# A change to a kernel

A Trainium2 kernel in raw Bass. Each change is traced through the code before it is run; then its result is given, and at the end why.

## The inputs

The reference program's inputs, by name, type and shape:

~~~text
L0_attn_embeddings: float32 [8, 512, 128]
L0_attn_Wq: float32 [16, 128, 8]
L0_attn_bq: float32 [16, 8]
L0_attn_Wk: float32 [16, 128, 8]
L0_attn_bk: float32 [16, 8]
L0_attn_Wv: float32 [16, 128, 8]
L0_attn_bv: float32 [16, 8]
L0_attn_Wo: float32 [128, 128]
L0_attn_bo: float32 [128]
L0_ffn_gate_w: float32 [8, 128]
L0_ffn_gate_b: float32 [8]
L0_ffn_w1: float32 [8, 128, 176]
L0_ffn_b1: float32 [8, 176]
L0_ffn_w3: float32 [8, 128, 176]
L0_ffn_b3: float32 [8, 176]
L0_ffn_w2: float32 [8, 176, 128]
L0_ffn_b2: float32 [8, 128]
L0_ffn_sw1: float32 [128, 176]
L0_ffn_sb1: float32 [176]
L0_ffn_sw3: float32 [128, 176]
L0_ffn_sb3: float32 [176]
L0_ffn_sw2: float32 [176, 128]
L0_ffn_sb2: float32 [128]
L0_c: float32 [8, 128]
L0_wmod: float32 [128, 768]
L1_attn_W_qkv: float32 [128, 384]
L1_attn_b_qkv: float32 [384]
L1_attn_W_proj: float32 [128, 128]
L1_attn_b_proj: float32 [128]
L1_ffn_W_fc: float32 [512, 128]
L1_ffn_W_proj: float32 [128, 512]
L1_c: float32 [8, 128]
L1_wmod: float32 [128, 768]
~~~

## The kernel

This version passes the check below. Parts that the changes do not touch are left out, as marked.

~~~python
from contextlib import ExitStack
import concourse.bass as bass
from concourse import mybir
F32 = mybir.dt.float32
F32R = mybir.dt.float32r
BF16 = mybir.dt.bfloat16
U32 = mybir.dt.uint32
ALU = mybir.AluOpType
ACT = mybir.ActivationFunctionType
AX = mybir.AxisListType
P = 128
NBATCH, SEQ, D = 8, 512, 128
HEADS, DK = 16, 8
TILES = SEQ // P
GROUP = 4
GROUPS = HEADS // GROUP
# ... lines 17 to 23 left out
HPAD = HTILES * P
# ... lines 25 to 43 left out
    at, where = 0, {}
# ... lines 45 to 61 left out
def semaphores(nc, ctx, phase, names):
    return {n: ctx.enter_context(nc.semaphore(f"{phase}_{n}")) for n in names.split()}
# ... lines 64 to 67 left out
def setup_phase(nc, dram, sb):
    x, ident = sb["x"], sb["ident"]
    with ExitStack() as ctx:
        def tile(name, shape, dt=F32):
            return ctx.enter_context(nc.sbuf_tensor(name, shape, dt))
# ... lines 73 to 80 left out
        ps = ctx.enter_context(nc.psum_tensor("setup_ps", [P, 3, 512], F32))
        fb = ctx.enter_context(nc.psum_tensor("setup_front", [P, 4, 512], F32))
        s = semaphores(nc, ctx, "su", "c x0 wmod columns load zero ident tanh sil mm mods scaled chain vp bop")
        front = sb["at"][0]
        s["apart"] = sb["apart"]
        block = ctx.enter_context(nc.Block())
        @block.sync
        def _(sp):
            sp.dma_start(cT[:], dram["c"]).then_inc(s["c"], 16)
            sp.dma_start(x[:, 0:SEQ].rearrange("p (t d) -> p t d", t=TILES),
                         dram["x"][0].rearrange("(t p) d -> p t d", p=P)).then_inc(s["x0"], 16)
            sp.dma_start(wmod[:], dram["wmod"]).then_inc(s["wmod"], 16)
            sp.dma_start(sb["columns"][:], dram["columns"]).then_inc(s["columns"], 16)
            front_rows(sp, dram, sb, 0, 0, front["const"])
            for name in ("maskq", "maskk"):
                sp.dma_start(sb[name][:], dram[name]).then_inc(front["const"], 16)
            sp.dma_start(x[:, SEQ:2 * SEQ].rearrange("p (t d) -> p t d", t=TILES),
                         dram["x"][1].rearrange("(t p) d -> p t d", p=P)).then_inc(sb["x1"], 16)
            sp.dma_start(sb["rows"][:], dram["rows"].partition_broadcast(P)).then_inc(s["load"], 16)
# ... lines 100 to 169 left out
        def _(v):
# ... lines 171 to 209 left out
            v.wait_ge(front["p1"], 1)
            v.tensor_copy(parts["k1"][:], full[:]).then_inc(front["p1"], 1)
            v.wait_ge(front["p1"], 2)
            v.wait_ge(front["p2"], 1)
            v.tensor_tensor(parts["k2"][:], full[:], parts["k1"][:], ALU.subtract).then_inc(front["p2"], 1)
# ... lines 215 to 225 left out
def finish_gather(sp, sb, s, b):
    sp.wait_ge(s["oev"], GROUPS * (b + 1))
    if b > 0:
        sp.wait_ge(s["ctx"], b)
    sp.dma_start(sb["den"][:], sb["Oev"][DENS::VW, :, :]).then_inc(s["compact"], 16)
    sp.dma_start(sb["ctxN"][:], sb["Oev"][0::VW // DK, :, :]).then_inc(s["gath"], 16)
def finish_recip(v, sb, s, b):
    v.wait_ge(s["compact"], 16 * (b + 1))
    if b > 0:
        v.wait_ge(s["rdram"], 16 * b)
    v.reciprocal(sb["rden"][:], sb["den"][:]).then_inc(s["rden"], 1)
def finish_spread(sp, sb, s, b):
    sp.wait_ge(s["rden"], b + 1)
    if b > 0:
        sp.wait_ge(s["dden"], 16 * GROUP * b)
    sp.dma_start(sb["rdram"], sb["rden"][:]).then_inc(s["rdram"], 16)
    sp.wait_ge(s["rdram"], 16 * (b + 1))
    for i in range(GROUP):
        sp.dma_start(sb["denB"][DK * GROUPS * i:DK * GROUPS * (i + 1), :],
                     sb["rdram"][GROUPS * i:GROUPS * (i + 1), :].unsqueeze(0).to_broadcast([DK, GROUPS, SEQ]))\
          .then_inc(s["dden"], 16)
def finish_context(v, sb, s, b):
    v.wait_ge(s["gath"], 16 * (b + 1))
    v.wait_ge(s["dden"], 16 * GROUP * (b + 1))
    v.tensor_tensor(sb["ctxT"][:], sb["ctxN"][:], sb["denB"][:], ALU.mult).then_inc(s["ctx"], 1)
def finish_weights(p, sb, s, layer, b):
    if b > 0:
        p.wait_ge(s["xup"], b)
    gate = sb[f"gateA{layer}"]
    p.tensor_tensor(sb["wog"][:], sb[f"wo{layer}"], gate[:, b, :], ALU.mult).then_inc(s["wog"], 1)
    p.tensor_tensor(sb["brow"][:], sb["bopB"][:, layer, :], gate[:, b, :], ALU.mult).then_inc(s["brow"], 1)
    p.wait_ge(s["brow"], b + 1)
    xb = sb["x"][:, b * SEQ:(b + 1) * SEQ].rearrange("p (t d) -> p t d", t=TILES)
    p.tensor_tensor(xb, xb, both(sb["brow"][:], TILES), ALU.add).then_inc(s["wog"], 1)
def finish_project(pe, sb, s, b, bank):
    pe.wait_ge(s["ctx"], b + 1)
    pe.wait_ge(s["wog"], 2 * (b + 1))
    for t in range(TILES):
        last = pe.matmul(bank[:, t * P:(t + 1) * P], sb["ctxT"][:, t * P:(t + 1) * P], sb["wog"][:],
                         start=True, stop=True)
    return last
def finish_add(v, sb, s, b, bank):
    xb = sb["x"][:, b * SEQ:(b + 1) * SEQ]
    v.tensor_tensor(xb, xb, bank, ALU.add).then_inc(s["xup"], 1)
# ... lines 270 to 314 left out
def front_v(nc, sb, s, n, src):
    nc.scalar.activation(sb["VP"][:, n % 2, :, :, 0::VW // DK], src.rearrange("p (t h d) -> p t h d", t=TILES, h=HEADS),
                         ACT.Copy).then_inc(s["s_read"], 1)
def front_split(p, sb, s, which, n):
# ... lines 319 to 322 left out
    p.tensor_scalar(parts[f"{which}1"][:], full[:], 1.0, 0.0, ALU.mult, ALU.add).then_inc(s["p1"], 1)
    p.wait_ge(s["p1"], k)
    p.tensor_tensor(parts[f"{which}2"][:], full[:], parts[f"{which}1"][:], ALU.subtract).then_inc(s["p2"], 1)
def front_rows(sp, dram, sb, layer, half, sem):
    for r in range(2):
        sp.dma_start(sb["QP"][6 + r::DK, half], dram[f"spareq{layer}"][r]).then_inc(sem, 16)
        sp.dma_start(sb["KP"][6 + r::DK, half], dram[f"sparek{layer}"][r]).then_inc(sem, 16)
def front_stack(sp, sb, s, which, n, read):
    k = 2 * n + (1 + which)
    for part in range(3):
        if part == 0:
            sp.wait_ge(s["s_read"], read)
        elif part == 1:
            sp.wait_ge(s["p1"], k)
        else:
            sp.wait_ge(s["p2"], k)
# ... lines 339 to 342 left out
def lead_scores(pe, sb, s, m, out):
    G, t = divmod(m, 2 * TILES)
# ... lines 345 to 356 left out
def lead_reduce(v, sb, s, m, src):
    G, t = divmod(m, 2 * TILES)
    v.wait_ge(s["m_fill"], m + 1)
    v.tensor_reduce(sb["mx"][:, G % 2, :, t % 2, t // 2], src, AX.X, ALU.max).then_inc(s["m_read"], 1)
def group_shifts(p, sb, s, G, shift):
    top = sb["mx"][:, G % 2].rearrange("p c a t -> p (c a t)")
    nm32, nmx = sb["nm32"], sb["nmx"]
    p.tensor_scalar(nm32[:, G % 2, :], top, -1.0, shift, ALU.mult, ALU.add)
    p.tensor_scalar(nmx[:, G % 2, 0, :], top, -1.0, shift, ALU.mult, ALU.add).then_inc(s["nm0"], 1)
    p.wait_ge(s["nm0"], G + 1)
    p.tensor_tensor(nmx[:, G % 2, 1, :], nm32[:, G % 2, :], nmx[:, G % 2, 0, :], ALU.subtract).then_inc(s["nmx"], 1)
def group_rows(sp, sb, s, G):
    b, g = divmod(G, GROUPS)
# ... lines 370 to 372 left out
def scaled_values(p, sb, s, n, read):
    p.wait_ge(s["s_read"], read)
    cols = sb["VD"][:, n % 2, :, :, 0::VW // DK]
    p.tensor_tensor(cols, sb["VP"][:, n % 2, 0:TILES - 1, :, 0::VW // DK],
                    sb["decay"][:].unsqueeze(1).unsqueeze(3).to_broadcast([P, TILES - 1, HEADS, DK]),
                    ALU.mult).then_inc(s["vd"], 1)
def attention_phase(nc, dram, sb, layer):
    causal = layer == 0
    ph = f"at{layer}"
    VP, Oev = sb["VP"], sb["Oev"]
    QP, KP, idb = sb["QP"], sb["KP"], sb["idb"]
    with ExitStack() as ctx:
        def tile(name, shape, dt=F32):
            return ctx.enter_context(nc.sbuf_tensor(f"{ph}_{name}", shape, dt))
        if causal:
            E0 = tile("E0", [P, 2, GROUP, SEQ])
            E13 = tile("E13", [P, 2, GROUP, SEQ])
            E2 = tile("E2", [P, 2, 2, SEQ])
            maskq, maskk = sb["maskq"], sb["maskk"]
        else:
            E = tile("E", [P, TILES, GROUP, SEQ])
            VD, factor, decay = sb["VD"], sb["factor"], sb["decay"]
        mx, nm32, nmx, nrow = (sb[n] for n in ("mx", "nm32", "nmx", "nrow"))
        def bank(name, n=1):
            return ctx.enter_context(nc.psum_tensor(f"{ph}_{name}", [P, n, 512], F32))
        Mb, Sb, Ob = bank("Mb", 4), bank("Sb", 3), bank("Ob")
        s = sb["attention"] = sb["at"][layer]
        ex, spk = sb["ex"], sb["sp"]
        pk = [s["stackedq"], s["stackedk"]]
        mrow = [s[f"rows{g}"] for g in range(GROUPS)]
        block = ctx.enter_context(nc.Block())
        last_b = NBATCH - 1
        ALLG = NBATCH * GROUPS
        BPG = 6 if causal else 8
        LEAD = 11 if causal else LEAD1
        START = -LEAD if causal else 0
        BPB = BPG * GROUPS
        BEATS = BPB * NBATCH
# ... lines 411 to 417 stand in the diff
        NCH = sum(len(c) for c in CHUNKS.values())
        OEV_AT = max(CHUNKS)
        END = BEATS + OEV_AT - BPG + 1
        NEXT_FILLS = {(6, 16): "eln", (6, 20): "elog", (7, 10): "erw"} if causal else {(6, 20): "sln"}
        EARLY = {-2: "ln", 1: "q", 4: "k"} if causal else {0: "ln", 3: "q", 6: "k"}
        FIRST = 2
        UNITS = 3 if causal else 4
        UNIT_OF = {0: 0, 1: 1, 3: 1, 2: 2} if causal else {0: 0, 1: 1, 2: 2, 3: 3}
        CH_DONE = (2, 4, 5) if causal else (2, 4, 6, 8)
        def slots_S(beat):
            if not 0 <= beat < BEATS:
                return []
            G, t = divmod(beat, BPG)
            if causal and t >= 4:
                return [("exp", G, t, t - 4)]
            return [("exp", G, t, 0), ("exp", G, t, 1)]
        def fills(beat):
            out = []
            if (beat + 4) % BPG == 0 and 0 <= (beat + 4) // BPG < ALLG:
                out.append(("max", (beat + 4) // BPG))
            n, at = divmod(beat, BPB)
            if beat in EARLY:
                out.append((EARLY[beat], 1))
            for name, when, lead in (("ln", LN_AT, 2), ("q", Q_AT, 2), ("k", K_AT, 2), ("v", V_AT, 1)):
                if at == when and (FIRST if lead == 2 else 1) <= n + lead <= last_b:
                    out.append((name, n + lead))
            if (n, at) in NEXT_FILLS:
                out.append((NEXT_FILLS[(n, at)], 0))
            return out
        def chunks(beat):
            return [(beat - off) // BPG for off in CHUNKS if (beat - off) % BPG == 0 and 0 <= (beat - off) // BPG < ALLG], \
                   [off for off in CHUNKS if (beat - off) % BPG == 0 and 0 <= (beat - off) // BPG < ALLG]
        def out_of(beat):
            n, at = divmod(beat, BPB)
            return n - 1 if at == OUT_AT and 1 <= n <= last_b else None
        def m_of(beat):
            m = beat + LEAD
            return divmod(m, BPG) if 0 <= m < BPG * ALLG else None
# ... lines 456 to 458 left out
        if not causal:
            s_slot[("max", 0)] = len(s_slot)
            for m in range(LEAD):
                m_slot[("max",) + divmod(m, BPG)] = m
        for beat in range(START, END):
            for name in slots_S(beat) + fills(beat):
                s_slot[name] = len(s_slot)
            if m_of(beat) is not None:
                m_slot[("max",) + m_of(beat)] = len(m_slot)
            if out_of(beat) is not None:
                m_slot[("out", out_of(beat))] = len(m_slot)
        def done_S(b):
            G = GROUPS * (b + 1) - 1
            return s_slot[("exp", G, BPG - 1, 1)] + 1
        @block.tensor
        def _(pe):
# ... lines 475 to 491 left out
            def max_T(G):
                out = open_S(("max", G))
                pe.wait_ge(s["nmx"], G + 1)
                pe.transpose(out[0:32, 0:P // 2].bitcast(BF16), nmx[:, G % 2].rearrange("p a c -> p (a c)"),
                             idb[:]).then_inc(s["s_fill"], 1)
            def max_score(G, t):
                b, g = divmod(G, GROUPS)
# ... lines 499 to 532 left out
                            last = piece(c, a, qt, a * w, False)
                last.then_inc(s["m_fill"], 1)
            def key_score(G, t, c):
                b, g = divmod(G, GROUPS)
                if t == 0 and c == 0:
                    pe.wait_ge(mrow[g], 32 * (b + 1))
                out = open_S(("exp", G, t, c))
                p0 = ROWS_H * c
                def piece(a, kt, q0, at):
                    return pe.matmul(out[:, at:at + SEQ - q0], KP[p0:p0 + ROWS_H, b % 2, 2 * g + a, kt * P:(kt + 1) * P],
                                     QP[p0:p0 + ROWS_H, b % 2, 2 * g + a, q0:SEQ], start=True, stop=True)
                if not causal:
                    last = piece(t % 2, t // 2, 0, 0)
                elif t < 2:
                    last = piece(t, 0, 0, 0)
                elif t < 4:
                    piece(t - 2, 1, P, 0)
                    last = piece(t - 2, 3, 3 * P, 3 * P)
                else:
                    for a in range(2):
                        last = piece(a, 2, 2 * P, 2 * P * a)
                last.then_inc(s["s_fill"], 1)
            def weights_of(b, G, kt, i, lo):
                h = GROUP * (G % GROUPS) + i
                if not causal and lo >= (kt + 1) * P:
                    return VD[:, b % 2, kt, h, :]
                return VP[:, b % 2, kt, h, :]
            def values(G, off):
                b = G // GROUPS
                for kt, lo, hi in CHUNKS[off]:
                    pe.wait_ge(s["diag"], UNITS * G + UNIT_OF[kt] + 1)
                    if kt == 0 and lo == 0:
                        if G > 0:
                            pe.wait_ge(s["oev"], G)
                        if G % GROUPS == 0:
                            pe.wait_ge(s["s_read"], s_slot[("v", b)] + 1)
                            if not causal:
                                pe.wait_ge(s["vd"], b + 1)
                    cut = (kt + 1) * P
                    spans = [(lo, cut), (cut, hi)] if not causal and lo < cut < hi else [(lo, hi)]
                    for q0, q1 in spans:
                        for i in range(GROUP):
                            if not causal:
                                moving = E[:, kt, i, q0:q1]
                            elif kt == 0:
                                moving = E0[:, G % 2, i, q0:q1]
                            elif kt == 1:
                                moving = E13[:, G % 2, i, q0 - P:q1 - P]
                            elif kt == 3:
                                moving = E13[:, G % 2, i, q0:q1]
                            else:
                                moving = E2[:, G % 2, i % 2, (i // 2 - 1) * 2 * P + q0:(i // 2 - 1) * 2 * P + q1]
                            last = pe.matmul(Ob[VW * i:VW * (i + 1), 0, q0:q1], weights_of(b, G, kt, i, q0), moving,
                                             start=(kt == 0 and q0 == 0), stop=False, skip_group_check=True)
                    last.then_inc(s["pv"], 1)
            def start_spikes():
                out = open_S(("sln", 0))
                pe.wait_ge(spk["norm"], 1)
                for t in range(TILES):
                    last = pe.transpose(out[:, t * P:(t + 1) * P], sb["xn"][:, t, :], sb["ident"][:])
                last.then_inc(s["s_fill"], 1)
            def start_experts(name):
                out = open_S((name, 0))
                if name == "eln":
                    pe.wait_ge(ex["norm"], 1)
                    for t in range(TILES):
                        last = pe.transpose(out[:, t * P:(t + 1) * P], sb["xn"][:, t, :], sb["ident"][:])
                elif name == "elog":
                    pe.wait_ge(s["s_read"], s_slot[("eln", 0)] + 1)
                    for t in range(TILES):
                        last = pe.matmul(out[:, t * EXPERTS:(t + 1) * EXPERTS], sb["hT"][:, t * P:(t + 1) * P],
                                         sb["gate_w"][:], start=True, stop=True)
                else:
                    pe.wait_ge(ex["ch"], ROUTE_STEPS)
                    for t in range(TILES):
                        last = pe.transpose(out[0:ALL_EXP, t * P:(t + 1) * P], sb["route"]["rw"][:, t, :], sb["ident"][:])
                last.then_inc(s["s_fill"], 1)
            def out_proj(b):
                out = open_M(("out", b))
                finish_project(pe, sb, s, b, out[:, 0, :]).then_inc(s["m_fill"], 1)
# ... lines 613 to 618 stand in the diff
                    values(G, off)
                for name in fills(beat):
                    if name[0] == "max":
                        max_T(name[1])
                    elif name[0] == "ln":
                        norm_T(name[1])
                    elif name[0][0] == "e":
                        start_experts(name[0])
                    elif name[0] == "sln":
# ... lines 628 to 635 stand in the diff
                n = s_slot[name]
                a.wait_ge(s["s_fill"], n + 1)
                return Sb[:, n % 3, :]
            def read_hT(n):
                src = filled(("ln", n))
                front_hT(nc, sb, s, layer, n, src)
            def read_qk(which, n):
                src = filled((which, n))
                if n > 0:
                    a.wait_ge(pk["qk".index(which)], 96 * n)
                front_qk(nc, sb, s, layer, which, src)
            def read_v(n):
                src = filled(("v", n))
                if n >= 2:
                    a.wait_ge(s["pv"], NCH * GROUPS * (n - 1))
                front_v(nc, sb, s, n, src)
            def shift_rows(G):
                src = filled(("max", G))
                if G >= 2:
                    a.wait_ge(mrow[(G - 2) % GROUPS], 32 * ((G - 2) // GROUPS + 1))
                nc.scalar.activation(nrow[:, G % 2, :], src[0:32, 0:P // 2].bitcast(BF16), ACT.Copy)\
                  .then_inc(s["s_read"], 1)
            def exp(G, t, c):
                src = filled(("exp", G, t, c))
                if not causal:
                    kt, a0 = t // 2, t % 2
                    if a0 == 0 and c == 0 and G > 0:
                        a.wait_ge(s["pv"], NCH * (G - 1) + CH_DONE[kt])
                    dst = E[:, kt, 2 * a0 + c, :]
                else:
                    if t % 2 == 0 and c == 0 and G > 1:
                        a.wait_ge(s["pv"], NCH * (G - 2) + CH_DONE[t // 2])
                    dst = (E0[:, G % 2, 2 * t + c, :] if t < 2 else
                           E13[:, G % 2, 2 * (t - 2) + c, :] if t < 4 else E2[:, G % 2, c, :])
                nc.scalar.activation(dst, src, ACT.Exp).then_inc(s["s_read"], 1)
            def start_spikes():
                src = filled(("sln", 0))
                nc.scalar.activation(sb["hT"][:], src, ACT.Identity, bias=sb["mods"][:, 1, 2, 0:1],
                                     scale=sb["mods"][:, 1, 3, 0:1]).then_inc(s["s_read"], 1)
            def start_experts(name):
                src = filled((name, 0))
                if name == "eln":
                    nc.scalar.activation(sb["hT"][:], src, ACT.Identity, bias=sb["mods"][:, 0, 2, 0:1],
                                         scale=sb["mods"][:, 0, 3, 0:1]).then_inc(s["s_read"], 1)
                elif name == "elog":
                    nc.scalar.activation(sb["route"]["raw"][:], src[:, 0:TILES * EXPERTS].rearrange("p (t e) -> p t e", t=TILES),
                                         ACT.Copy).then_inc(s["s_read"], 1)
                else:
                    a.wait_ge(ex["zero"], 1)
                    nc.scalar.activation(sb["hs"][RW_AT:RW_AT + ALL_EXP, 0, 1, :], src[0:ALL_EXP, :], ACT.Copy)\
                      .then_inc(s["s_read"], 1)
            def read_O(G):
                b, g = divmod(G, GROUPS)
                a.wait_ge(s["pv"], NCH * (G + 1))
                if g == 0 and b > 0:
                    a.wait_ge(s["gath"], 16 * b)
                    a.wait_ge(s["compact"], 16 * b)
                nc.scalar.activation(Oev[:, g, :], Ob[:, 0, :], ACT.Copy).then_inc(s["oev"], 1)
            for beat in range(START, END):
                for _, G, t, c in slots_S(beat):
                    exp(G, t, c)
# ... lines 697 to 702 stand in the diff
                if causal and divmod(beat, BPB) == (7, 1):
                    route_exp(nc, a, sb, ex, 0)
                for name in fills(beat):
                    if name[0] == "max":
                        shift_rows(name[1])
                    elif name[0] == "ln":
                        read_hT(name[1])
                    elif name[0] == "v":
                        read_v(name[1])
                    elif name[0][0] == "e":
                        start_experts(name[0])
                    elif name[0] == "sln":
                        start_spikes()
                    else:
                        read_qk(*name)
        @block.vector
        def _(v):
            def reduce_max(G, t):
                n = m_slot[("max", G, t)]
                v.wait_ge(s["m_fill"], n + 1)
                if t == 0 and G >= 2:
                    v.wait_ge(s["nmx"], G - 1)
                src = Mb[:, 2 * (n % 2):2 * (n % 2) + 2, :]
                if not causal:
                    v.tensor_reduce(mx[:, G % 2, :, t % 2, t // 2], src, AX.X, ALU.max).then_inc(s["m_read"], 1)
                elif t < 4:
                    qt = 3 - t // 2
                    v.tensor_reduce(mx[:, G % 2, :, t % 2, qt], src[:, :, 0:(qt + 1) * P], AX.X, ALU.max)\
                     .then_inc(s["m_read"], 1)
                else:
# ... lines 733 to 736 left out
            def add_out(b):
# ... lines 738 to 740 left out
                v.wait_ge(s["xup"], b + 1)
                v.sem_inc(s["m_read"], 1)
            for beat in range(START, END):
                if m_of(beat) is not None:
                    reduce_max(*m_of(beat))
                if out_of(beat) is not None:
                    add_out(out_of(beat))
                n, at = divmod(beat, BPB)
# ... lines 749 to 758 left out
                if causal and (n, at) == (4, 3):
                    v.wait_ge(sb["experts_loaded"], 48)
                    v.tensor_scalar(sb["hi"]["w1"][:], sb["w_raw"]["w1"][:], 1.0, None, ALU.mult).then_inc(ex["hi1"], 1)
                if causal and (n, at) == (4, 15):
                    v.wait_ge(ex["hi1"], 1)
                    v.tensor_tensor(sb["lo"]["w1"][:], sb["w_raw"]["w1"][:], sb["hi"]["w1"][:].bitcast(F32), ALU.subtract)\
                     .then_inc(ex["lo1"], 1)
                if causal and (n, at) == (5, 3):
                    v.wait_ge(ex["hi3"], 1)
                    v.tensor_tensor(sb["lo"]["w3"][:], sb["w_raw"]["w3"][:], sb["hi"]["w3"][:].bitcast(F32), ALU.subtract)
# ... lines 769 to 798 left out
        def _(p):
# ... lines 800 to 806 left out
            def shifts(G):
                p.wait_ge(s["m_read"], m_slot[("max", G, BPG - 1)] + 1)
# ... lines 809 to 813 left out
            def diagonal(G, u):
                if not causal:
                    p.wait_ge(s["s_read"], s_slot[("exp", G, 2 * u + 1, 1)] + 1)
                    g = G % GROUPS
                    blocks = E[:, u, :, u * P:(u + 1) * P]
                    p.tensor_tensor(blocks, blocks, factor[:, GROUP * g:GROUP * (g + 1), :], ALU.mult)\
                     .then_inc(s["diag"], 1)
                    return
                p.wait_ge(s["s_read"], s_slot[("exp", G, 2 * u + 1, 1)] + 1)
                if u == 0:
                    diags = (E0[:, G % 2, :, 0:P],)
                elif u == 1:
                    diags = (E13[:, G % 2, :, 0:P], E13[:, G % 2, :, SEQ - P:SEQ])
                else:
                    diags = (E2[:, G % 2].rearrange("p c (a q) -> p (c a) q", a=2)[:, :, 0:P],)
                for blocks in diags:
                    last = p.affine_select(out=blocks, in_=blocks, compare_op=ALU.is_ge, fill=0.0, base=0,
                                           pattern=[[0, GROUP], [1, P]], channel_multiplier=-1)
                last.then_inc(s["diag"], 1)
            for beat in range(START, END + 2):
                if beat >= 2 and (beat - 2) % 2 == 0:
                    G, t = divmod(beat - 2, BPG)
                    if G < ALLG:
                        diagonal(G, t // 2)
                n, at = divmod(beat, BPB)
                G, off = divmod(beat + LEAD - BPG, BPG)
                if off == 0 and 0 <= G < ALLG:
                    shifts(G)
                if causal and beat == -7:
                    front_powers(p, sb, s, 1)
                    normalise(1)
                if EARLY.get(beat) in ("q", "k"):
                    split(EARLY[beat], 1)
                if at == LN_AT - 4 and 2 <= n + 2 <= last_b:
# ... lines 848 to 854 stand in the diff
                if not causal and (n, at) in ((6, 13), (7, 3)):
                    spike_powers(p, sb, spk, n - 6)
                if causal and (n, at) == (6, 6):
                    p.memset(sb["hs"][:, :, 1, :], 0.0).then_inc(ex["zero"], 1)
                if causal and (n, at) == (6, 12):
                    expert_powers(p, sb, ex, 0)
                if causal and (n, at) == (6, 18):
                    p.wait_ge(s["s_read"], s_slot[("eln", 0)] + 1)
# ... lines 863 to 872 stand in the diff
                if n >= 2:
                    sp.wait_ge(s["s_fill"], done_S(n - 2))
                front_stack(sp, sb, s, which, n, s_slot[("qk"[which], n)] + 1)
            def send_rows(G):
                sp.wait_ge(s["s_read"], s_slot[("max", G)] + 1)
                group_rows(sp, sb, s, G)
            if causal:
                front_rows(sp, dram, sb, layer, 1, s["const2"])
                send_rows(0)
                sp.dma_start(sb["x"][:, 2 * SEQ:].rearrange("p (m d) -> p m d", d=D),
                             dram["x"][2:].rearrange("b (t p) d -> p (b t) d", p=P)).then_inc(sb["x_rest"], 16)
            for b in range(NBATCH):
                if b == 0:
                    sp.wait_ge(s["const2"], 64)
                if b == 0:
                    send_rows(1)
                    stack(1, 0)
                    stack(1, 1)
                elif b < last_b:
                    stack(b + 1, 0)
                    send_rows(GROUPS * b + 1)
# ... lines 894 to 902 stand in the diff
                if b > 0:
                    finish_gather(sp, sb, s, b - 1)
                send_rows(GROUPS * b + 2)
                if b == 0 and causal:
                    sp.wait_ge(sb["gates_sent"], 16)
                    sp.dma_start(sb["gates"][:, :, 0:2 * P], sb["gates_dram"][:, 0:2 * P].partition_broadcast(P))\
                      .then_inc(sb["gates_ready"], 16)
                if b == 2 and causal:
                    sp.dma_start(sb["gates"][:, :, 2 * P:4 * P], sb["gates_dram"][:, 2 * P:4 * P].partition_broadcast(P))\
                      .then_inc(sb["gates_late"], 16)
                if b > 0:
                    finish_spread(sp, sb, s, b - 1)
                send_rows(GROUPS * b + 3)
                if b < last_b:
                    send_rows(GROUPS * b + 4)
            if causal:
                sp.wait_ge(s["s_read"], s_slot[("erw", 0)] + 1)
                sp.dma_start(sb["rw_dram"][0], sb["hs"][RW_AT:RW_AT + EXPERTS, 0, 1, :]).then_inc(ex["rwd"], 16)
def expert_stats(v, sb, s, bn):
    r = sb["route"]
    for t in range(TILES):
        last = v.bn_stats(r["st"][:, t, :], sb["x"][:, bn * SEQ + t * P:bn * SEQ + (t + 1) * P])
    last.then_inc(s["stats"], 1)
    v.wait_ge(s["stats"], 2 * bn + 1)
    for t in range(TILES):
        last = v.bn_aggr(r["mv"][:, t, :], r["st"][:, t, :])
    last.then_inc(s["stats"], 1)
    v.wait_ge(s["stats"], 2 * bn + 2)
    v.tensor_scalar(r["ve"][:], r["mv"][:, :, 1], EPS, None, ALU.add).then_inc(s["veps"], 1)
def expert_powers(p, sb, s, bn):
# ... lines 933 to 982 left out
def expert_phase(nc, dram, sb):
    x, ident, gate, mods = sb["x"], sb["ident"], sb["gateB0"], sb["mods"]
    gate_w, b1, b3 = (sb[n] for n in ("gate_w", "b1", "b3"))
    with ExitStack() as ctx:
        def tile(name, shape, dt=F32):
            return ctx.enter_context(nc.sbuf_tensor(f"ex_{name}", shape, dt))
        hi, lo, w2, hs, rw = sb["hi"], sb["lo"], sb["w2"], sb["hs"], sb["route"]["rw"]
# ... lines 990 to 999 left out
        def bank(name, n=1):
            return ctx.enter_context(nc.psum_tensor(f"ex_{name}", [P, n, 512], F32))
        Ab, Bb, Fb, Yb, Tb = bank("Ab", 2), bank("Bb", 2), bank("Fb", 2), bank("Yb"), bank("Tb")
        s = sb["ex"]
        at = sb["attention"]
        nx = sb["at"][1]
        block = ctx.enter_context(nc.Block())
        N = HTILES
        last_b = NBATCH - 1
# ... lines 1009 to 1015 left out
        def _(sp):
# ... lines 1017 to 1021 left out
            def spread_weights(bn, half, tiles):
                sp.wait_ge(s["rwd"], 16 * (bn + 1))
                for j in tiles:
# ... lines 1025 to 1027 left out
                    for e, p0, p1 in experts_of(j):
                        sp.dma_start(R[p0:p1, r % RING, :], sb["rw_dram"][half, e:e + 1, :].partition_broadcast(p1 - p0))\
# ... lines 1030 to 1034 left out
            front_rows(sp, dram, sb, 1, 0, nx["const"])
            front_rows(sp, dram, sb, 1, 1, nx["const2"])
            spread_weights(0, 0, range(RING, ROUTED))
            sp.dma_start(sb["decay"][:], dram["decay"]).then_inc(nx["table"], 16)
            sp.dma_start(sb["factor"][:], dram["alibi"]).then_inc(nx["table"], 16)
# ... lines 1040 to 1048 left out
        def _(p):
# ... lines 1050 to 1054 left out
            def update_x(b):
                xb = x[:, bass.ds(b * SEQ, SEQ)]
                wait_apart(s, p, s["t1"], b + 1)
                p.tensor_tensor(xb, xb, t1[:], ALU.add).then_inc(s["xup"], 1)
            def body(b, half):
# ... lines 1060 to 1067 left out
                if b == 1:
                    p.memset(sb["VD"][:], 0.0).then_inc(nx["vdz"], 1)
                if b == 2:
                    p.wait_ge(nx["table"], 32)
                    p.wait_ge(nx["vdz"], 1)
# ... lines 1073 to 1091 left out
        def _(a):
# ... lines 1093 to 1100 left out
            def read_rw(bn, half):
# ... lines 1102 to 1105 left out
                nc.scalar.activation(hs[RW_AT:RW_AT + ALL_EXP, half, 1, :], Tb[0:ALL_EXP, 0, :], ACT.Copy)\
# ... lines 1107 to 1115 left out
            def silu(b, j, n):
                q = (13 * (n % 2) + j) % 2
                a.wait_ge(s["z"], N * b + (j + 1))
                if j < SHARED:
# ... lines 1120 to 1122 left out
                    dst, src = hs[0:rows, n % 2, j, :], z[0:rows, q, :]
                else:
# ... lines 1125 to 1127 left out
                    dst, src = th[:, r % 2, :], z[:, q, :]
                nc.scalar.activation(dst, src, ACT.Silu).then_inc(s["th"], 1)
# ... lines 1130 to 1138 left out
            def shift_rows():
                a.wait_ge(nx["s_fill"], 5)
                nc.scalar.activation(sb["nrow"][:, 0, :], Tb[0:32, 0, 0:P // 2].bitcast(BF16), ACT.Copy)\
# ... lines 1142 to 1161 left out
        def _(v):
# ... lines 1163 to 1180 left out
            def gated(b):
                v.wait_ge(s["y"], b + 1)
                if not is_int(b, 0):
                    v.wait_ge(s["xup"], b)
# ... lines 1185 to 1187 left out
            def body(b, half):
                for j in range(N):
# ... lines 1190 to 1199 left out
                    if b in (FRONT_AT - 1, last_b) and j == 4:
                        n = int(b == last_b)
                        v.wait_ge(s["xup"], n + 1)
                        front_stats(v, sb, nx, n)
                        front_aggregate(v, sb, nx, n)
                    if not is_int(b, last_b):
                        if j == 0:
                            if b + 1 == last_b:
                                v.wait_ge(at["xup"], NBATCH)
# ... lines 1209 to 1228 left out
        def _(pe):
# ... lines 1230 to 1249 left out
            def up(b, j, half):
# ... lines 1251 to 1256 left out
                for bankk, w in ((Ab, "w1"), (Bb, "w3")):
                    pe.matmul(bankk[:, q, :], hi[w][:, cols], h_hi[half][:], start=True, stop=False)
                    pe.matmul(bankk[:, q, :], hi[w][:, cols], h_lo[half][:], start=False, stop=False)
                    last = pe.matmul(bankk[:, q, :], lo[w][:, cols], h_hi[half][:], start=False, stop=True)
                last.then_inc(s["up"], 1)
            def down(b, j, half):
# ... lines 1263 to 1273 left out
                for t in range(TILES):
                    last = pe.matmul(Yb[:, 0, t * P:(t + 1) * P], hidden[:, t * P:(t + 1) * P], w2[:, j, :],
# ... lines 1276 to 1280 left out
            def body(b, half):
                for j in range(N):
# ... lines 1283 to 1289 left out
                    if b == FRONT_AT and j in (1, 3, 5, 7):
                        step = j // 2
                        if step == 0:
                            pe.wait_ge(at["xup"], NBATCH)
# ... lines 1294 to 1302 left out
                    if b == last_b and j == 8:
                        pe.wait_ge(s["free"], 3 * NBATCH)
                        pe.wait_ge(nx["nmx"], 1)
                        pe.transpose(Tb[0:32, 0, 0:P // 2].bitcast(BF16), sb["nmx"][:, 0].rearrange("p a c -> p (a c)"),
# ... lines 1307 to 1338 left out
def spike_phase(nc, dram, sb, out):
# ... lines 1340 to 1342 left out
    last_b = NBATCH - 1
    with ExitStack() as ctx:
        def tile(name, shape, dt=F32):
            return ctx.enter_context(nc.sbuf_tensor(f"sp_{name}", shape, dt))
# ... lines 1347 to 1351 left out
        def bank(name, n=1):
            return ctx.enter_context(nc.psum_tensor(f"sp_{name}", [P, n, 512], F32))
# ... lines 1354 to 1356 left out
        at = sb["attention"]
        block = ctx.enter_context(nc.Block())
        @block.gpsimd
        def _(p):
            def gated(b):
                p.wait_ge(s["lvl"], STEPS * (b + 1))
                if b > 0:
                    p.wait_ge(s["xup"], b)
# ... lines 1365 to 1369 left out
                p.tensor_tensor(xb, xb, t1[:], ALU.add).then_inc(s["xup"], 1)
# ... lines 1371 to 1378 left out
        def _(sp):
            finish_gather(sp, sb, at, last_b)
            finish_spread(sp, sb, at, last_b)
            for b in range(NBATCH):
                sp.wait_ge(s["xup"], b + 1)
# ... lines 1384 to 1449 left out
        def _(v):
# ... lines 1451 to 1460 left out
            for b in range(NBATCH + 1):
# ... lines 1462 to 1470 left out
                if b == 2:
                    v.wait_ge(s["proj"], 1)
                    finish_add(v, sb, at, last_b, Pb[:, 0, :])
                    v.wait_ge(at["xup"], NBATCH)
# ... lines 1475 to 1477 left out
def build(nc, dram, out):
    with ExitStack() as ctx:
        sb = {}
        def tile(name, shape, dt=F32):
            sb[name] = ctx.enter_context(nc.sbuf_tensor(name, shape, dt))
        tile("x", [P, NBATCH * SEQ])
        tile("ident", [P, P])
        tile("mhalf", [P, TILES])
        tile("mods", [P, 2, 4, NBATCH])
        tile("Oev", [P, GROUPS, SEQ])
        tile("ctxN", [P, SEQ])
        tile("den", [P, SEQ // 8])
        tile("rden", [P, SEQ // 8])
        tile("denB", [P, SEQ])
        tile("ctxT", [P, SEQ])
        tile("VP", [P, 2, TILES, HEADS, VW])
        tile("wog", [P, P])
        tile("brow", [P, P])
        tile("bopB", [P, 2, P])
        tile("bop", [1, 2, P])
        tile("QP", [P, 2, HEADS // 2, SEQ], BF16)
        tile("KP", [P, 2, HEADS // 2, SEQ], BF16)
        tile("idb", [P, P], BF16)
        tile("maskq", [P, P], BF16)
        tile("maskk", [P, P], BF16)
        tile("mx", [P, 2, 2, 2, TILES])
        tile("nm32", [P, 2, GROUP * TILES])
        tile("nmx", [P, 2, 2, GROUP * TILES], BF16)
        tile("nrow", [2 * GROUP * TILES, 2, P], BF16)
        tile("xn", [P, TILES, P])
        tile("hT", [P, SEQ])
        tile("st", [P, TILES, 6])
        tile("mv", [P, TILES, 2])
        for name in ("ve", "nmean", "rstd"):
            tile(name, [P, TILES])
        sb["parts"] = {n: ctx.enter_context(nc.sbuf_tensor(n, [P, SEQ], BF16)) for n in ("q0", "q1", "q2", "k0", "k1", "k2")}
        sb["full"] = {n: ctx.enter_context(nc.sbuf_tensor(f"full_{n}", [P, SEQ], F32)) for n in "qk"}
        sb["at"] = [semaphores(
            nc, ctx, f"at{layer}", "const const2 table veps rstd norm s_fill s_read m_fill m_read stackedq stackedk "
            "rows0 rows1 rows2 rows3 r p1 p2 nm0 nmx diag vd vdz pv oev compact gath rden rdram dden ctx wog brow xup")
            for layer in range(2)]
        tile("ones", [1, P])
        sb["gates_dram"] = nc.dram_tensor("gates_dram", (NBATCH, 4 * P), F32, kind="Internal").ap()
        sb["rdram"] = nc.dram_tensor("rdram", (HEADS, SEQ), F32, kind="Internal").ap()
        sb["keep"] = ctx
        tile("gate_rows", [NBATCH, 4 * P])
        tile("gates", [P, NBATCH, 4 * P])
        tile("columns", [P, COLUMNS["end"]])
        tile("rows", [P, ROWS["end"]])
        for layer in range(2):
            for i, n in enumerate("AB"):
                k = 2 * layer + i
                sb[f"gate{n}{layer}"] = sb["gates"][:, :, k * P:(k + 1) * P]
        for whole, parts in (("columns", COLUMNS), ("rows", ROWS)):
            names = list(parts)
            for n, after in zip(names, names[1:]):
                sb[n] = sb[whole][:, parts[n]:parts[after]]
        for n in ("x1", "x_rest", "gates_late", "gates_sent", "gates_ready", "stored", "apart"):
            sb[n] = ctx.enter_context(nc.semaphore(n))
        sb["sp"] = semaphores(nc, ctx, "sp", "load stats veps rstd norm fill hT up relu sq down lvl gate proj t1 xup")
        setup_phase(nc, dram, sb)
        with ExitStack() as expert_ctx:
            def expert_tile(name, shape, dt=F32):
                return expert_ctx.enter_context(nc.sbuf_tensor(f"ex_{name}", shape, dt))
            sb["ex"] = semaphores(nc, expert_ctx, "ex", "loaded zero hi1 lo1 hi3 stats veps rstd norm fill free hT hhi "
                                  "hlo proj ch exp rwT rwd up u3 z th hh down y t1 xup")
            sb["experts_loaded"] = sb["ex"]["loaded"]
            sb["spread"] = semaphores(nc, expert_ctx, "ex_spread", " ".join(str(c) for c in range(RING)))
            sb["rw_dram"] = nc.dram_tensor("rw_dram", (2, EXPERTS, SEQ), F32, kind="Internal").ap()
            for n in ("hi", "lo"):
                sb[n] = {w: expert_tile(f"{w}_{n}", [P, HPAD], F32R) for w in ("w1", "w3")}
            sb["w2"] = expert_tile("w2", [P, HTILES, D])
# ... lines 1550 to 1557 left out
            with ExitStack() as raw_ctx:
                sb["w_raw"] = {n: raw_ctx.enter_context(nc.sbuf_tensor(f"{n}_raw", [P, HPAD], F32)) for n in ("w1", "w3")}
                attention_phase(nc, dram, sb, 0)
            for name, shape in (("factor", [P, HEADS, P]), ("decay", [P, HEADS]),
                                ("VD", [P, 2, TILES - 1, HEADS, VW])):
                sb[name] = ctx.enter_context(nc.sbuf_tensor(name, shape, F32, side="right"))
            expert_phase(nc, dram, sb)
        tile("wfc", [P, FFN])
        tile("wproj", [P, FFN // P, P])
        attention_phase(nc, dram, sb, 1)
        spike_phase(nc, dram, sb, out)
# ... lines 1569 to 1593 left out
def constants(np):
# ... lines 1595 to 1601 left out
    for layer in range(2):
# ... lines 1603 to 1605 left out
        if layer == 1:
            for kt in range(TILES - 1):
                for part in range(3):
                    r, d = spare[3 * kt + part]
                    q[r, :, d] = si[part][kt].reshape(HEADS // 2, 2, SEQ).transpose(1, 0, 2)
                    k[r, :, d] = inside[kt].astype("bfloat16")
# ... lines 1612 to 1622 left out
def layout(np, i):
# ... lines 1624 to 1628 left out
    def by_strip(w):
        return w.reshape(GROUPS, GROUP, DK, D).transpose(1, 2, 0, 3).reshape(D, D)
    def by_strip_rows(v):
        return v.reshape(GROUPS, GROUP, DK).transpose(1, 2, 0).reshape(D, 1)
# ... lines 1633 to 1654 left out
    w2 = np.zeros((HPAD, D), np.float32)
    w2[0:HID] = np.asarray(i["L0_ffn_sw2"])
    w2[P + RW_AT:P + RW_AT + EXPERTS] = np.asarray(i["L0_ffn_b2"])
    w2[P + RW_AT + EXPERTS] = np.asarray(i["L0_ffn_sb2"])
    w2[SHARED * P:] = np.asarray(i["L0_ffn_w2"]).reshape(-1, D)
    d["w2"] = f(w2.reshape(HTILES, P, D).transpose(1, 0, 2))
# ... lines 1661 to 1666 left out
def kernel(**inputs):
# ... lines 1668 to 1672 left out
    dram = {n: nc.dram_tensor(f"in_{n}", a.shape, mybir.dt.from_np(a.dtype), kind="ExternalInput").ap()
            for n, a in arrays.items()}
    out = nc.dram_tensor("out", (NBATCH, SEQ, D), F32, kind="ExternalOutput").ap()
    build(nc, dram, out)
    r = run_bass_kernel_spmd(nc, [{f"in_{n}": a for n, a in arrays.items()}], core_ids=[0])
    return r.results[0]["out"]
~~~

## The check

Each version is built for the chip and then run in the instruction-level simulator with its race detector on. The run must end, and the outputs must be finite and agree with the reference within bounds. A version can fail by a data race, a semaphore race, a deadlock, NaN or inf, wrong values, a read of memory that it has not written, or a refusal by the build. The simulator fills memory that was never written with NaN and refuses most reads of bytes that still belong to an earlier tile. The race detector takes semaphore waits and drains, with what follows from them, as order. Queue order serves between TensorE's matmuls and transposes, except in the row-tile case below; on another engine it does not order a compute instruction's write after an earlier compute instruction's read, whatever the distance. It also counts as data races, when nothing orders them, two engines on one PSUM bank and 32-partition quadrant, reads included; two matmuls from different row tiles of one tiling mode into one bank and quadrant; and two Pool instructions in which different Q7 cores both read or both write the same 16 partitions, the cores being counted from each operand's start partition. A wait on an engine's compute instruction covers its earlier compute instructions. Most reads of SBUF or PSUM bytes last written under another tensor's name are refused, padding included.

## Change 1, to the kernel above

~~~diff
--- before.py
+++ after.py
@@ -411,7 +411,8 @@
         SHIFT = 0.0 if causal else ALIBI_SHIFT
         LN_AT, Q_AT, K_AT, V_AT, RECIP_AT, CTX_AT, OUT_AT = (
             (14, 17, 20, 6, 9, 17, 19) if causal else (24, 26, 28, 8, 10, 20, 22))
-        CHUNKS = ({5: ((0, 0, 256),), 6: ((0, 256, 512),), 7: ((1, 128, 512),), 8: ((3, 384, 512),), 9: ((2, 256, 512),)}
+        WEIGHTS_AT = BPB + 2 if causal else OUT_AT + 3
+        CHUNKS = ({5: ((0, 0, 256),), 6: ((0, 256, 512),), 7: ((1, 128, 512),), 8: ((3, 384, 512), (2, 256, 512))}
                   if causal else
                   {6: ((0, 0, 256), (0, 256, 512)), 7: ((1, 0, 256),), 8: ((1, 256, 512),), 9: ((2, 0, 256),),
                    10: ((2, 256, 512),), 11: ((3, 0, 256),), 12: ((3, 256, 512),)})
@@ -613,6 +614,8 @@
             for beat in range(START, END):
                 if m_of(beat) is not None:
                     max_score(*m_of(beat))
+                if out_of(beat) is not None:
+                    out_proj(out_of(beat))
                 for _, G, t, c in slots_S(beat):
                     key_score(G, t, c)
                 for G, off in zip(*chunks(beat)):
@@ -628,8 +631,6 @@
                         start_spikes()
                     else:
                         project(*name)
-                if out_of(beat) is not None:
-                    out_proj(out_of(beat))
         @block.scalar
         def _(a):
             def filled(name):
@@ -697,6 +698,9 @@
                 G, off = divmod(beat - OEV_AT, BPG)
                 if off == 0 and 0 <= G < ALLG:
                     read_O(G)
+                if causal and beat % BPB == 12 and 1 <= beat // BPB <= 3:
+                    w, src = ((sb["w_raw"]["w1"], "w1"), (sb["w_raw"]["w3"], "w3"), (sb["w2"], "w2"))[beat // BPB - 1]
+                    a.dma_start(w[:], dram[src]).then_inc(sb["experts_loaded"], 16)
                 if causal and divmod(beat, BPB) == (4, 12):
                     a.wait_ge(sb["experts_loaded"], 48)
                     nc.scalar.activation(sb["hi"]["w3"][:], sb["w_raw"]["w3"][:], ACT.Copy).then_inc(ex["hi3"], 1)
@@ -848,7 +852,7 @@
                     front_powers(p, sb, s, n + 2)
                 if at == LN_AT - 3 and 2 <= n + 2 <= last_b:
                     normalise(n + 2)
-                if at == Q_AT + 1 and FIRST <= n + 2 <= last_b:
+                if at == Q_AT + (2 if causal else 1) and FIRST <= n + 2 <= last_b:
                     split("q", n + 2)
                 if at == K_AT + 1 and FIRST <= n + 2 <= last_b:
                     split("k", n + 2)
@@ -863,10 +867,10 @@
                     expert_split(p, sb, ex, 0, sb["h_hi0"][:], sb["h_lo0"][:])
                 if not causal and at == V_AT + 1 and 1 <= n + 1 <= last_b:
                     decayed(n + 1)
-                if at == OUT_AT + 3 and 0 <= n <= last_b:
-                    if n == 0:
+                if at == WEIGHTS_AT % BPB and 0 <= n - WEIGHTS_AT // BPB <= last_b:
+                    if n == WEIGHTS_AT // BPB:
                         p.wait_ge(sb["gates_ready" if causal else "gates_late"], 16)
-                    finish_weights(p, sb, s, layer, n)
+                    finish_weights(p, sb, s, layer, n - WEIGHTS_AT // BPB)
         @block.sync
         def _(sp):
             def stack(n, which):
@@ -894,9 +898,6 @@
                     stack(b + 1, 1)
                 else:
                     send_rows(GROUPS * b + 1)
-                if 1 <= b <= 3 and causal:
-                    dst, src = ((sb["w_raw"]["w1"], "w1"), (sb["w_raw"]["w3"], "w3"), (sb["w2"], "w2"))[b - 1]
-                    sp.dma_start(dst[:], dram[src]).then_inc(sb["experts_loaded"], 16)
                 if b == 0 and not causal:
                     for name in ("wfc", "wproj"):
                         sp.dma_start(sb[name][:], dram[name]).then_inc(spk["load"], 16)
~~~

### Trace

1. Hunks in the diff's order.
 - New `WEIGHTS_AT` (26 when causal, `OUT_AT + 3` = 25 otherwise). Causal `CHUNKS` loses key 9, and chunk (2,256,512) joins offset 8; PSUM `Ob`, semaphores `pv`, `diag`, `oev`.
 - PE calls `out_proj` after `max_score` and before `key_score`; PSUM `Mb`, waits on `ctx` and `wog`.
 - The old `out_proj` call is deleted.
 - ACT issues the three expert weight DMAs at beats 36, 60, 84; `w_raw`, `w2`, `experts_loaded`.
 - The causal Pool `split("q")` moves from at 18 to at 19; `p1`, `p2`.
 - `finish_weights` uses `WEIGHTS_AT`; `wog`, `brow`, `x`, `gates_ready`.
 - The sync queue loses the three weight DMAs.

2. Chunk constants. Causal: BPG 6, BPB 24, LEAD 11, BEATS 192. `NCH = sum(len(c) ...)` = 1+1+1+2 = 5, as before. `OEV_AT = max(CHUNKS)` = 8, and `END` = 192+8-6+1 = 195. `last.then_inc(s["pv"], 1)` stands inside the `for kt, lo, hi` loop, so offset 8 raises `pv` twice. Order within a group is kt0, kt0, kt1, kt3, kt2. `CH_DONE` = (2,4,5) still means E0 read after 2, E13 after 4, E2 after 5. The layer 1 table is untouched.

3. Is kt2's data ready at the earlier beat? `values(G, 8)` runs at PE beat 6G+8 and waits `diag` >= 3G+2 for kt3, then >= 3G+3 for kt2. `diagonal(G, 2)` is at Pool beat 6G+6 and waits for `exp(G, 5, 1)`, an ACT item of beat 6G+5 whose fill is PE beat 6G+5. For G=0 these are 8, 6, 5; for G=31 they are 194, 192, 191. The wait is kept and nothing in it points forward, so neither race nor cycle arises.

4. `Ob` accumulation and reading. `start` is true only for kt 0, q0 0. The Trainium skill's PSUM page states that this clears written bits over the whole bank in the quadrants written, and later matmuls add or overwrite element by element. kt3 on 384:512 followed by kt2 on 256:512 lands on columns kt0 already wrote. `read_O` waits `pv` >= 5(G+1), so both chunks of offset 8 are in. The next group's first chunk is at beat 6G+11 and waits `oev` >= G+1. No engine shares the bank unordered.

5. Can `read_O`, one beat earlier, block ACT in a cycle? ACT at beat 6G+8 does its exps first, then waits `pv`. PE fills those scores before `values` in the same beat, so they never hang on `read_O`. The max fill falls on the same beat (mod 6 = 2) and follows on both engines. For g=0 and b>0, `read_O(4b)` at ACT beat 24b+8 also waits `gath` and `compact` >= 16b. `finish_gather(b-1)` needs `oev` 4b, which is ACT beat 24b+2. Ahead of it on the sync queue stand `stack(b+1, ·)` and `send_rows(4b+1)`. The latter waits for the max slot filled at 6(4b+1)-4 = 24b+2. All printed waits lie earlier. `group_rows` has left-out lines; nothing printed ties them to beat 24b+8.

6. Last trips. The PE and ACT loops end at beat 194, which contains `values(31, 8)` and `read_O(31)`. Pool runs to END+1 = 196.

7. `out_proj` order. `m_slot` numbers max before out in a beat; PE still does `max_score` then `out_proj`, and the vector engine does `reduce_max` then `add_out`. The numbering matches. `s_slot` order is untouched because `out_proj` uses no S slot.

8. Can PE stall in `out_proj(b)` before `key_score`, while its inputs need that key score? With B=b+1, causal `out_proj` is at 24B+19. It needs `ctx` b+1, and `CTX_AT` is 17. `finish_context` needs `dden` from `finish_spread`, which follows `send_rows(4B+2)`, whose fill is beat 24B+8. The reciprocal belongs to `RECIP_AT` 9. The vector call sites are left out, but their named beats are below 19. In layer 1 the project is at 32B+22, the max fill at 32B+12, the reciprocal at 10 and the context at 20. Nothing in either chain waits on S work of the projection's own beat.

9. The M banks: `out_proj` takes the slot after the latest max's, hence the other pair (`2 * (n % 2)`). The slot's previous reader is covered by `open_M`, whose body is left out but whose slot sequence is unchanged. Its four matmuls each start and stop on separate columns, with no partial sum left open.

10. Weights timing, causal: at == 2 and n-1 in 0..7. First: beat 26, n=1, batch 0, with the `gates_ready` wait because n == 1. Middle: batch 3 at beat 98. Last: batch 7 at beat 194, inside Pool's range up to 196. At beat 2, n-1 = -1 is refused; negative beats are refused too. Layer 1: 25 // 32 = 0, 25 % 32 = 25, identical to before.

11. Does `wog` still arrive in time? Each batch adds two; `out_proj(b)` waits 2(b+1) at beat 24(b+1)+19, and the writer sits at 24(b+1)+2. For batch 0 that is 43 against 26, and for batch 6 it is 187 against 170. Batch 7 is written at 194, while its projection belongs to a later phase. Is the old `wog` still being read? `p.wait_ge(s["xup"], b)` covers the add of b-1, at 24b+19: for b=7 that is beat 187 before 194. The add follows the matmuls through `m_fill`. `brow` is covered by the same wait, and its reader by `brow` >= b+1.

12. The `x` update of batch b moves later. Its Pool add raises `wog`, PE waits for it, and `finish_add` reads the bank afterwards, so the two writes to `x` remain ordered. Normalisation of that batch is about two blocks earlier. Pool then passes `diagonal` waits on `s_read` for scores built from it, which orders those earlier reads before this write. `gates` columns 2P:4P, loaded in sync iteration 2, are disjoint from gateA0's 0:P.

13. Split. q at 19, k at 21: the `p1`/`p2` counts keep order q, k. The q fill is beat 17, and `stack(n, 0)` waits on `p1` and `p2`. `read_qk` waits for 96n on the stacked count before the next write. The stack needing them is in sync iteration n-1, a block later. No early split (beats 1 and 4 fills) is crossed.

14. ACT DMAs. `beat % 24 == 12` with blocks 1 to 3 gives 36, 60, 84, each once. SBUF destinations and DRAM sources are those of the deleted lines, and a plain, uncast copy from ACT is legal by the Trainium skill's DMA page. Both printed readers wait for the full 48: the vector engine at beat 99, ACT at beat 108. Partial counts from several DMAs therefore release nobody. The last issue at ACT beat 84 waits for nothing those readers do. `sb["w_raw"]` is evaluated only when causal, where it exists.

15. Is the memory beneath `w_raw` free at beat 36? It may be former setup space. The setup block has ended, and ACT has consumed 36 beats of fills fed by PE, Pool, vector and sync work. No printed line writes `w_raw` or `w2` otherwise in this phase. Removing the sync DMAs removes no wait.

16. Weighing: no printed line gives a fault. The riskiest new access is kt2's read of E2 one beat sooner, closed by `pe.wait_ge(s["diag"], UNITS * G + UNIT_OF[kt] + 1)` inside the chunk loop. Next is the later `wog` write, closed by the `wog` and `xup` waits. What remains uncertain is left-out lines such as those in `group_rows`. The forecast is that the version passes.

Verdict before the run: it passes the check (chance of passing: 88 in 100).

### Result

The version passed the check. It also gave the right result on a Trainium2 chip.

## Why change 1 passed

A near version failed with a data race:

~~~text
PsumBankConflict: PSUM bank conflict (core 0): Activation READ(at0_Ob) and the earlier PE WRITE(at0_Ob) both use PSUM bank 7, partitions 0-31, and nothing orders them: the earlier instruction is PE instruction #167 and engine Activation is only synchronized with PE instructions through #166.
Prior Instruction I-436 :  PE Matmult wait:S[at0_diag]>=2 out=[dt.float32@at0_Ob_set+384:[[512, 32], [1, 128]]] in=[dt.float32@at0_E13_set+384:[[4096, 128], [1, 128]], dt.float32@VP_set+1536:[[4096, 128], [1, 32]]] start_tensor_calc=False stop_tensor_calc=False tile_size=(128, 32) tile_position=(0, 0) 
[cut]
~~~

From that version to this one (the hunks that bear on the fault; 2 others are left out):

~~~diff
--- before.py
+++ after.py
@@ -565,11 +565,9 @@
                     if kt == 0 and lo == 0:
                         if G > 0:
-                            pe.wait_ge(s["oevl" if causal else "oev"], G)
+                            pe.wait_ge(s["oev"], G)
                         if G % GROUPS == 0:
                             pe.wait_ge(s["s_read"], s_slot[("v", b)] + 1)
                             if not causal:
                                 pe.wait_ge(s["vd"], b + 1)
-                    if causal and kt == 0 and lo > 0 and G > 0:
-                        pe.wait_ge(s["oev"], G)
                     cut = (kt + 1) * P
                     spans = [(lo, cut), (cut, hi)] if not causal and lo < cut < hi else [(lo, hi)]
@@ -688,11 +686,4 @@
                     nc.scalar.activation(sb["hs"][RW_AT:RW_AT + ALL_EXP, 0, 1, :], src[0:ALL_EXP, :], ACT.Copy)\
                       .then_inc(s["s_read"], 1)
-            def read_O_left(G):
-                b, g = divmod(G, GROUPS)
-                a.wait_ge(s["pv"], NCH * G + 3)
-                if g == 0 and b > 0:
-                    a.wait_ge(s["gath"], 16 * b)
-                    a.wait_ge(s["compact"], 16 * b)
-                nc.scalar.activation(Oev[:, g, 0:2 * P], Ob[:, 0, 0:2 * P], ACT.Copy).then_inc(s["oevl"], 1)
             def read_O(G):
                 b, g = divmod(G, GROUPS)
@@ -701,12 +692,9 @@
                     a.wait_ge(s["gath"], 16 * b)
                     a.wait_ge(s["compact"], 16 * b)
-                lo = 2 * P if causal else 0
-                nc.scalar.activation(Oev[:, g, lo:SEQ], Ob[:, 0, lo:SEQ], ACT.Copy).then_inc(s["oev"], 1)
+                nc.scalar.activation(Oev[:, g, :], Ob[:, 0, :], ACT.Copy).then_inc(s["oev"], 1)
             for beat in range(START, END):
                 for _, G, t, c in slots_S(beat):
                     exp(G, t, c)
                 G, off = divmod(beat - OEV_AT, BPG)
-                if causal and off == BPG - 1 and 0 <= G + 1 < ALLG:
-                    read_O_left(G + 1)
                 if off == 0 and 0 <= G < ALLG:
                     read_O(G)
~~~

The accumulator `Ob` is one PSUM bank that PE writes and ACT reads. The change moves the last chunk, kt 2, and `read_O` to causal beat 6G+8. `a.wait_ge(s["pv"], NCH * (G + 1))` keeps that right: offset 8 holds two chunks, the inner loop raises `pv` for each, and `NCH` stays 5. ACT therefore reads only after all five chunks. In the other direction, PE's first chunk of the next group waits with `pe.wait_ge(s["oev"], G)`.

The near version weakened both sides. `read_O_left` waited only for `NCH * G + 3` and read columns 0:256, while PE could already run chunk (3, 384, 512). The message fits G = 0: the matmul writes `at0_Ob_set+384` after `wait:S[at0_diag]>=2`, and its weights at `VP_set+1536` are kt 3. ACT was synchronized only through #166. The columns are disjoint, but the bank and partitions 0-31 are shared. The message calls that a conflict. The Trainium skill's PSUM page gives the same rule, counting by bank and quadrant, and reports wrong read data on trn2. The near version on a chip: not run. This version passed on a chip too, as reported; the simulator pass alone would not show that.

The trace in hindsight. Step 4 decided it, with steps 2 and 3: the full `pv` count before `read_O`, and `oev` before the next group.

Step 12, "about two blocks earlier": for batches 2 to 7, `normalise` is at 24(b-2)+11 and the weights at 24(b+1)+2, which is 63 beats, over two and a half blocks of 24.

Step 14, "Both printed readers wait for the full 48": the subtractions at beats 111 and 123 also read `w_raw`, behind `hi1` and `hi3`, and `down` reads `w2`.

Steps 5, 8 and 9 leaned on left-out lines (`group_rows`, the vector call sites, `open_M`), and step 15 on an inferred chain. The pass settles those doubts for this version.

To carry over. When PSUM chunks or their evacuation move in a schedule, check that the reader's wait covers every matmul issued to that bank and quadrant up to the read, and that the next write waits for the read; disjoint columns do not separate them.
